# A change to a kernel

A Trainium2 kernel in raw Bass. Each change is traced through the code before it is run; then its result is given, and at the end why.

## The inputs

From the reference program:

~~~python
kernel_name = 'mk_decoder_preln_d1_seqx_r4_97a3f2'
~~~

The reference program's inputs, by name, type and shape:

~~~text
x: float32 [32, 112, 256]
ctx_1024: float32 [32, 375, 256]
L0_attn_wq: float32 [256, 8, 128]
L0_attn_wk: float32 [256, 8, 128]
L0_attn_wv: float32 [256, 8, 128]
L0_attn_wo: float32 [8, 128, 256]
L0_ffn_w1: float32 [1024, 256]
L0_ffn_b1: float32 [1024]
L0_ffn_w2: float32 [256, 1024]
L0_ffn_b2: float32 [256]
~~~

## The kernel

This version passes the check below. Parts that the changes do not touch are left out, as marked.

~~~python
from contextlib import ExitStack
from typing import Any, NamedTuple
import numpy as np
import concourse.bass as bass
from concourse import mybir
F32 = mybir.dt.float32
F16 = mybir.dt.float16
F32R = mybir.dt.float32r
BF16 = mybir.dt.bfloat16
I16 = mybir.dt.int16
I32 = mybir.dt.int32
ACT = mybir.ActivationFunctionType
ALU = mybir.AluOpType
AX_X = mybir.AxisListType.X
P = 128
BANK = 512
SLOTS = 4
UNROLL = 4
LN_EPS, RMS_EPS = 1e-5, 1e-6
QK_SCALE = 1.0 / 128.0
QK_LIFT = 32.0
GELU_C0 = float(np.sqrt(2.0 / np.pi))
GELU_C1 = GELU_C0 * 0.044715
ACT_FRAC, W_FRAC = 16.0, 64.0
Q_MIN, Q_MAX = -128.0, 127.0
ROTARY_BASE = 2500
W_PEAK = 2.0 ** -15
W_FLOOR = 1e-33
TURN = (1, 0, 2, 3)
V_DROP = 16.0
EXPONENT = 0x7F800000
class Batch(NamedTuple):
    off: int
    def plus(self, d):
        return Batch(self.off + d)
    def inside(self, total):
        return 0 <= self.off < total
    def has(self, d):
        return self.off >= d
    @property
    def at(self):
        return slice(self.off, self.off + 1)
def done(j):
    return j.off + 1
def landed_once(j):
    return 16 * (j.off + 1)
def landed(j):
    return 16 * (j.off // SLOTS) + 16
def is_first(j):
    return j.off == 0
def decoder_layer(nc, x, ctx_rows, ctx_cols, wq, wk, wv, wo, w1_cols, b1, w2_cols, b2, tables, out):
    B, T, M = x.shape
    S = ctx_rows.shape[1]
    _, H, D = wq.shape
    HD = H * D
    F = b1.shape[0]
    MC = M // P
    FC = F // P
    SC = 3
    SP = S // SC
    HH = H // 2
    HALF = D // 2
    VW = D + 1
    OH = BANK // VW
    assert S == SC * SP and D == P and HH * T <= BANK and SP <= P and B % SLOTS == 0 and T % 16 == 0
    with ExitStack() as stack:
        def sb(name, shape, dt=F32):
            return stack.enter_context(nc.sbuf_tensor(name, shape, dt))
        def sem(name):
            return stack.enter_context(nc.semaphore(name))
# ... lines 71 to 130 left out
        xn2 = sb("xn2", [T, M])
# ... lines 132 to 147 left out
        psum = stack.enter_context(nc.psum_tensor("psum", [P, 8, BANK], F32))
# ... lines 149 to 175 left out
        y1_added, y2_added, y_ready, x2_done, x2_stats_done, x2_rstd_done = map(sem, ("y1_added", "y2_added", "y_ready", "x2_done", "x2_stats_done", "x2_rstd_done"))
        xn2_done, xn2T_ready, xn2T_copied, h_ready, h_squared, h_u_done = map(sem, ("xn2_done", "xn2T_ready", "xn2T_copied", "h_ready", "h_squared", "h_u_done"))
        tanh_done, g_done, ctxout_ready, x3_done, x3_stats_done, x3_rstd_done = map(sem, ("tanh_done", "g_done", "ctxout_ready", "x3_done", "x3_stats_done", "x3_rstd_done"))
        x3b_done, xq_int_done, xq_done, f0_ready, f1_ready, f0_int_done = map(sem, ("x3b_done", "xq_int_done", "xq_done", "f0_ready", "f1_ready", "f0_int_done"))
        f1_int_done, f0_q_done, f1_q_done, f2_ready, out_done, q_squared = map(sem, ("f1_int_done", "f0_q_done", "f1_q_done", "f2_ready", "out_done", "q_squared"))
# ... lines 181 to 201 left out
            def load_weights():
                sp.wait_ge(w_lo_done, 3 * MC)
                sp.dma_start(w1_raw, w1_cols).then_inc(w1_in, 16)
                sp.dma_start(w2_raw, w2_cols).then_inc(w2_in, 16)
            def load_ctxT(j):
                sp.dma_start(ctxT[:, j.off % 2], ctx_cols[j.at].rearrange("o (c p) s -> (o p) c s", p=P)).then_inc(
                    ctxT_landed[j.off % SLOTS], 16)
            def transpose_xq(j):
                sp.wait_ge(xq_done, done(j))
                sp.dma_start_transpose(xqT[:, :, :], xq[:, :]).then_inc(xqT_landed, 16)
            def load_x(j):
                if j.off < 2:
                    return
                if j.has(4):
                    sp.wait_ge(x2_done, done(j.plus(-4)))
                sp.dma_start(x_in[:, j.off % SLOTS, :], x[j.at].rearrange("o t m -> (o t) m")).then_inc(x_landed[j.off % SLOTS], 16)
            def transpose_k(j):
                sp.wait_ge(k_lo_done, done(j))
                sp.dma_start_transpose(qkT[:, 1], qk16[:, 1].rearrange("t l n -> t (l n)")).then_inc(kT_landed, 16)
            def store_out(j):
                if j.off >= B - 2:
                    sp.wait_ge(out_done, done(j))
                sp.dma_start(out[j.at].rearrange("o t m -> (o t) m"), y_out[:, j.off % SLOTS, :]).then_inc(out_stored[j.off % SLOTS], 16)
            def transpose_q(j):
                sp.wait_ge(q_lo_done, done(j))
                sp.dma_start_transpose(qkT[:, 0], qk16[:, 0].rearrange("t l n -> t (l n)")).then_inc(qT_landed, 16)
            def transpose_o(j):
                sp.wait_ge(o_lo_done, done(j))
                sp.dma_start_transpose(oT16[:, :, :], o16[:, :, :].rearrange("t l n -> t (l n)")).then_inc(oT_landed, 16)
            def load_ctx(j):
                sp.dma_start(ctx_in[:, j.off % 2], ctx_rows[j.at].rearrange("o (p c) m -> (o p) c m", c=SC)).then_inc(
                    ctx_landed[j.off % SLOTS], 16)
            def transpose_x(j):
                sp.wait_ge(xn_lo_done, done(j))
                if j.has(1):
                    sp.wait_ge(v1_ready, done(j.plus(-1)))
                sp.dma_start_transpose(xT16[:, :, :], xn16[:, :, :].rearrange("t l n -> t (l n)")).then_inc(xT_landed, 16)
            def body(i):
                a, c, d, e, g, i = (Batch(i + 3), Batch(i + 1), Batch(i - 0), Batch(i - 1), Batch(i - 3), Batch(i - 5))
                if e.inside(B):
                    load_ctxT(e)
                if g.inside(B):
                    transpose_xq(g)
                if a.inside(B):
                    load_x(a)
                if c.inside(B):
                    if c.off == 0:
                        load_weights()
                    transpose_k(c)
                if i.inside(B):
                    store_out(i)
                if c.inside(B):
                    transpose_q(c)
                if d.inside(B):
                    transpose_o(d)
                if e.inside(B):
                    load_ctx(e)
                if a.inside(B):
                    transpose_x(a)
# ... lines 261 to 273 left out
            def carry_wait():
                pool.tensor_tensor(pool_cell[:, :], pool_cell[:, :], pool_cell[:, :], ALU.mult)
            def root_weights():
                for n in TURN:
                    pool.wait_ge(w_sq_done, TURN.index(n) + 1)
                    pool.tensor_tensor(w_root[:, n:n + 1], w_sq[:, n:n + 1], nhalf[:, 0:1], ALU.pow).then_inc(w_root_done, 1)
            def variance_x(j):
                pool.wait_ge(x_stats_done, done(j))
                pool.tensor_tensor(ve[0][:, :], mv[0][:, 1:2], ln_eps[:, :], ALU.add).then_inc(x_var_done, 1)
            def add_b2(j):
                if j.has(1):
                    pool.wait_ge(out_done, done(j.plus(-1)))
                pool.tensor_tensor(x3b[:, :], x3[:, :], b2_rows[:, :], ALU.add).then_inc(x3b_done, 1)
            def root_x(j):
                pool.wait_ge(x_var_done, done(j))
                pool.tensor_tensor(rstd[0][:, :], ve[0][:, :], nhalf[0:T, 0:1], ALU.pow).then_inc(x_rstd_done, 1)
            def turn_k(j):
                pool.wait_ge(k_sin_done, done(j))
                pool.tensor_tensor(turn_c[:, 1, :], turn_c[:, 1, :], turn_s[:, 1, :], ALU.add).then_inc(k_turned, 1)
            def rms_root_k(j):
                pool.wait_ge(k_summed, done(j))
                if is_first(j):
                    pool.wait_ge(eps_done, TURN.index(1) + 1)
                pool.tensor_tensor(ms[:, 1, :], ss[:, 1, :], rms_eps[:, 1, :], ALU.add).then_inc(k_ms_done, 1)
                pool.wait_ge(k_ms_done, done(j))
                pool.tensor_tensor(rms[:, 1, :], ms[:, 1, :], nhalf[0:T, 0:H], ALU.pow).then_inc(k_rms_done, 1)
            def mask_later_keys(j):
                pool.wait_ge(exp_done, done(j))
                carry_wait()
                p = p_sb.rearrange("k (h t) -> k h t", h=H)
                pool.affine_select(out=p, in_=p, compare_op=ALU.is_ge, fill=0.0, base=0,
                                   pattern=[[0, H], [1, T]], channel_multiplier=-1).then_inc(p_done, 1)
            def root_x3(j):
                pool.wait_ge(x3_stats_done, done(j))
                pool.tensor_tensor(rstd[2][:, :], ve[2][:, :], nhalf[0:T, 0:1], ALU.pow).then_inc(x3_rstd_done, 1)
            def rms_root_q(j):
                pool.wait_ge(q_summed, done(j))
                if is_first(j):
                    pool.wait_ge(eps_done, TURN.index(0) + 1)
                pool.tensor_tensor(ms[:, 0, :], ss[:, 0, :], rms_eps[:, 0, :], ALU.add).then_inc(q_ms_done, 1)
                pool.wait_ge(q_ms_done, done(j))
                pool.tensor_tensor(rms[:, 0, :], ms[:, 0, :], nhalf[0:T, 0:H], ALU.pow).then_inc(q_rms_done, 1)
            def root_x2(j):
                pool.wait_ge(x2_stats_done, done(j))
                pool.tensor_tensor(ve[1][:, :], mv[1][:, 1:2], ln_eps[:, :], ALU.add).then_inc(x2_var_done, 1)
                pool.wait_ge(x2_var_done, done(j))
                pool.tensor_tensor(rstd[1][:, :], ve[1][:, :], nhalf[0:T, 0:1], ALU.pow).then_inc(x2_rstd_done, 1)
            def body(i):
                a, b, c, d, f, g = (Batch(i + 3), Batch(i + 2), Batch(i + 1), Batch(i - 0), Batch(i - 2), Batch(i - 3))
                if a.inside(B):
                    variance_x(a)
                if g.inside(B):
                    add_b2(g)
                if a.inside(B):
                    root_x(a)
                    if a.off == 0:
                        root_weights()
                if b.inside(B):
                    turn_k(b)
                    rms_root_k(b)
                if c.inside(B):
                    mask_later_keys(c)
                if f.inside(B):
                    root_x3(f)
                if b.inside(B):
                    rms_root_q(b)
                if d.inside(B):
                    root_x2(d)
# ... lines 342 to 344 left out
        def _(dve):
            def fixed(out_, in_):
                return dve.tensor_scalar(out_, in_, Q_MAX, Q_MIN, ALU.min, ALU.max)
            def heads(ap):
                return ap.rearrange("t (h d) -> t h d", h=H)
            def turn_cos(w, ps):
                return dve.tensor_tensor(turn_c[:, w, :].rearrange("t (b h d) -> t b h d", b=2, d=D),
                                         ps.rearrange("t b (h d) -> t b h d", d=D),
                                         cos_t[:, :].unsqueeze(1).unsqueeze(1).broadcast_to([T, 2, HH, D]), ALU.mult)
            def turn_sin(w, ps):
                halves = ps.rearrange("t b (h two f) -> t (b h) two f", two=2, f=HALF)[:, :, ::-1, :]
                table = sin_t[:, :].rearrange("t (two f) -> t two f", two=2).unsqueeze(1).broadcast_to([T, H, 2, HALF])
                return dve.tensor_tensor(turn_s[:, w, :].rearrange("t (h two f) -> t h two f", two=2, f=HALF), halves, table, ALU.mult)
            def bound_weights(n):
                dve.wait_ge(w_summed, TURN.index(n) + 1)
                dve.tensor_scalar(w_sq[:, n:n + 1], w_sum_ps[:, n:n + 1], W_FLOOR, None, ALU.max).then_inc(w_sq_done, 1)
            def lift_weights(n):
                dve.wait_ge(w_root_done, TURN.index(n) + 1)
                dve.tensor_scalar(w_lift[:, n:n + 1].bitcast(I32), w_root[:, n:n + 1].bitcast(I32), EXPONENT, None,
                                  ALU.bitwise_and).then_inc(w_lift_done, 1)
                dve.wait_ge(w_lift_done, TURN.index(n) + 1)
                lift = w_lift[0:T, n:n + 1]
                if n < 2:
                    if n == TURN[0]:
                        dve.wait_ge(const_done, 6)
                    dve.tensor_scalar(rms_eps[:, n, :], eps_0[:, :], lift, lift, ALU.mult, ALU.mult).then_inc(eps_done, 1)
            def split_projection(n):
                for c in range(MC):
                    dve.wait_ge(w_hi_done, TURN.index(n) * MC + c + 1)
                    dve.scalar_tensor_tensor(out=wqkv[:, 1, c, n, :], in0=w_raw[:, c, n, :], scalar=w_lift[:, n:n + 1],
                                             in1=wqkv[:, 0, c, n, :], op0=ALU.mult, op1=ALU.subtract).then_inc(w_lo_done, 1)
            def split_wo():
                dve.wait_ge(wo_done, 1)
                dve.scalar_tensor_tensor(out=wo16[:, 1, :, :], in0=wo_raw[:, :, :], scalar=w_lift[:, 3:4], in1=wo16[:, 0, :, :],
                                         op0=ALU.mult, op1=ALU.subtract).then_inc(wo_done, 1)
                dve.tensor_scalar(o_unit[:, :], w_lift[0:T, 2:3], w_lift[0:T, 3:4], 1.0 / V_DROP,
                                  ALU.mult, ALU.mult).then_inc(o_unit_done, 1)
                dve.wait_ge(o_unit_done, 1)
                dve.reciprocal(y_unit[:, :], o_unit[:, :]).then_inc(y_unit_done, 1)
            def prepare_projections():
                one, two, three = TURN[0:3]
                bound_weights(one)
                bound_weights(two)
                lift_weights(one)
                lift_weights(two)
                split_projection(one)
                bound_weights(three)
                lift_weights(three)
                split_projection(two)
                split_projection(three)
                dve.wait_ge(table_in, 32)
            def prepare_wo():
                bound_weights(3)
                lift_weights(3)
                split_wo()
            def clip_weights(n):
                dve.wait_ge(w_int_done, n + 1)
                dst = (w1T[:, :, :, :].rearrange("p m c f -> p (m c f)"), w2T[:, :, :].rearrange("p c m -> p (c m)"))[n]
                fixed(dst, (w1_int[:, :], w2_int[:, :])[n]).then_inc(w_q_done, 1)
            def fixed_biases():
                dve.wait_ge(b_in, 32)
                dve.tensor_scalar(b1_int[:, :], b1_raw[:, :], W_FRAC, None, ALU.mult).then_inc(b_int_done, 1)
                dve.tensor_scalar(b2_int[:, :], b2_raw[:, :], W_FRAC, None, ALU.mult).then_inc(b_int_done, 1)
                dve.wait_ge(b_int_done, 2)
                fixed(b1_clip[:, :], b1_int[:, :]).then_inc(b_clip_done, 1)
                fixed(b2_clip[:, :], b2_int[:, :]).then_inc(b_clip_done, 1)
                dve.wait_ge(b_clip_done, 2)
                dve.tensor_scalar(b1_col[:, :], b1_clip[:, :], ACT_FRAC / W_FRAC, None, ALU.mult).then_inc(b_done, 1)
                dve.tensor_scalar(b2_rows[:, :], b2_clip[:, :], 1.0 / W_FRAC, None, ALU.mult).then_inc(b_done, 1)
            def invert_sums(j):
                dve.wait_ge(o_ready, done(j))
                full = H // OH
                rest = H - full * OH
                for ps, hs, nb in ((o_ps[:, 0:full, :], slice(0, full * OH), full),
                                   (o_ps[:, full:full + 1, 0:rest * VW], slice(full * OH, H), 1)):
                    last = dve.reciprocal(rden[:, hs].rearrange("t (b h) -> t b h", b=nb).unsqueeze(3),
                                          ps.rearrange("t b (h e) -> t b h e", e=VW)[:, :, :, D:VW])
                last.then_inc(rden_done, 1)
            def stats_x2(j):
                dve.wait_ge(x2_done, done(j))
                dve.bn_stats(stat[1][:, :], x2[:, j.off % 2, :]).then_inc(x2_bn_done, 1)
                dve.wait_ge(x2_bn_done, done(j))
                dve.memset(wait_cell[:, 1:2], 0.0)
                dve.bn_aggr(mv[1][:, :], stat[1][:, :]).then_inc(x2_stats_done, 1)
            def split_q(j):
                dve.wait_ge(q_hi1_done, done(j))
                for h in range(H):
                    at = slice(h * D, (h + 1) * D)
                    last = dve.scalar_tensor_tensor(out=qk16[:, 0, 1, at], in0=turn_c[:, 0, at], scalar=rms[:, 0, h:h + 1],
                                                    in1=qk16[:, 0, 0, at], op0=ALU.mult, op1=ALU.subtract)
                last.then_inc(q_lo_done, 1)
            def normalise_x2(j):
                dve.wait_ge(x2_rstd_done, done(j))
                dve.tensor_scalar(xn2[:, :], x2[:, j.off % 2, :], mv[1][:, 0:1], rstd[1][:, 0:1], ALU.subtract, ALU.mult).then_inc(xn2_done, 1)
            def stats_x(j):
                dve.wait_ge(x_landed[j.off % SLOTS], landed(j))
                dve.bn_stats(stat[0][:, :], x_in[:, j.off % SLOTS, :]).then_inc(x_bn_done, 1)
                dve.wait_ge(x_bn_done, done(j))
                dve.memset(wait_cell[:, 0:1], 0.0)
                dve.bn_aggr(mv[0][:, :], stat[0][:, :]).then_inc(x_stats_done, 1)
            def residual_out(j):
                dve.wait_ge(f2_ready, done(j))
                if j.has(4):
                    dve.wait_ge(out_stored[(j.plus(-4)).off % SLOTS], landed(j.plus(-4)))
                if j.off == B - 1:
                    dve.wait_ge(x3b_done, done(j))
                dve.scalar_tensor_tensor(out=y_out[:, j.off % SLOTS, :], in0=f2_ps, scalar=1.0 / (ACT_FRAC * W_FRAC),
                                         in1=x3b[:, :], op0=ALU.mult, op1=ALU.add).then_inc(out_done, 1)
            def split_o(j):
                dve.wait_ge(o_hi_done, done(j))
                dve.tensor_tensor(o16[:, 1, :], on[:, :], o16[:, 0, :], ALU.subtract).then_inc(o_lo_done, 1)
            def turn_cos_k(j):
                dve.wait_ge(k_squared, done(j))
                turn_cos(1, k_ps).then_inc(k_cos_done, 1)
            def turn_sin_k(j):
                turn_sin(1, k_ps).then_inc(k_sin_done, 1)
            def residual_ctx(j):
                dve.wait_ge(ctxout_ready, done(j))
                if j.has(1):
                    dve.wait_ge(x3b_done, done(j.plus(-1)))
                dve.scalar_tensor_tensor(out=x3[:, :], in0=ctx_ps, scalar=0.5, in1=x2[:, j.off % 2, :], op0=ALU.mult, op1=ALU.add).then_inc(x3_done, 1)
            def sum_squares_k(j):
                dve.tensor_reduce(ss[:, 1, :], heads(sq[:, 1, :]), AX_X, ALU.add).then_inc(k_summed, 1)
            def turn_cos_q(j):
                dve.wait_ge(q_squared, done(j))
                if 1 <= j.off <= 4:
                    dve.wait_ge(q_lo_done, done(j.plus(-1)))
                turn_cos(0, q_ps).then_inc(q_cos_done, 1)
            def normalise_x(j):
                dve.wait_ge(x_rstd_done, done(j))
                dve.tensor_scalar(xn1[:, :], x_in[:, j.off % SLOTS, :], mv[0][:, 0:1], rstd[0][:, 0:1],
                                  ALU.subtract, ALU.mult).then_inc(xn_done, 1)
            def stats_x3(j):
                dve.wait_ge(x3_done, done(j))
                dve.bn_stats(stat[2][:, :], x3[:, :]).then_inc(x3_bn_done, 1)
                dve.wait_ge(x3_bn_done, done(j))
                dve.memset(wait_cell[:, 2:3], 0.0)
                dve.bn_aggr(mv[2][:, :], stat[2][:, :]).then_inc(x3_mv_done, 1)
                dve.wait_ge(x3_mv_done, done(j))
                dve.tensor_scalar(ve[2][:, :], mv[2][:, 1:2], LN_EPS, 1.0 / ACT_FRAC ** 2, ALU.add, ALU.mult).then_inc(x3_stats_done, 1)
            def gelu_inner(j):
                dve.wait_ge(h_squared, done(j))
                dve.scalar_tensor_tensor(out=h_t[:, :], in0=h_sq[:, :], scalar=GELU_C0, in1=h_ps, op0=ALU.add, op1=ALU.mult).then_inc(h_u_done, 1)
            def clip_hidden1(j):
                if j.off >= B - 2:
                    dve.wait_ge(f1_int_done, done(j))
                dve.tensor_scalar(f_q[:, 1 * FC // 2:2 * FC // 2, :].rearrange("p c t -> p (c t)"),
                                  f_int[:, 1 * FC // 2 * T:2 * FC // 2 * T], Q_MAX, None, ALU.min).then_inc(f1_q_done, 1)
            def split_xn(j):
                dve.wait_ge(xn_hi_done, done(j))
                dve.tensor_tensor(xn16[:, 1, :], xn1[:, :], xn16[:, 0, :], ALU.subtract).then_inc(xn_lo_done, 1)
            def sum_squares_q(j):
                dve.tensor_reduce(ss[:, 0, :], heads(sq[:, 0, :]), AX_X, ALU.add).then_inc(q_summed, 1)
            def turn_sin_q(j):
                turn_sin(0, q_ps).then_inc(q_sin_done, 1)
            def quantise_x3(j):
                dve.wait_ge(x3_rstd_done, done(j))
                dve.tensor_scalar(xq_int[:, :], x3[:, :], mv[2][:, 0:1], rstd[2][:, 0:1], ALU.subtract, ALU.mult).then_inc(xq_int_done, 1)
            def turn_q(j):
                dve.wait_ge(q_sin_done, done(j))
                dve.tensor_tensor(turn_c[:, 0, :], turn_c[:, 0, :], turn_s[:, 0, :], ALU.add).then_inc(q_turned, 1)
            def clip_hidden0(j):
                if j.off >= B - 4:
                    dve.wait_ge(f0_int_done, done(j))
                dve.tensor_scalar(f_q[:, 0 * FC // 2:1 * FC // 2, :].rearrange("p c t -> p (c t)"),
                                  f_int[:, 0 * FC // 2 * T:1 * FC // 2 * T], Q_MAX, None, ALU.min).then_inc(f0_q_done, 1)
            def clip_x3(j):
                dve.wait_ge(xq_int_done, done(j))
                fixed(xq[:, :], xq_int[:, :]).then_inc(xq_done, 1)
            def gelu_outer(j):
                dve.wait_ge(tanh_done, done(j))
                dve.scalar_tensor_tensor(out=g[:, :], in0=h_t[:, :], scalar=1.0, in1=h_ps, op0=ALU.add, op1=ALU.mult).then_inc(g_done, 1)
            def residual_attention(j):
                dve.wait_ge(y0_added, done(j))
                if is_first(j):
                    dve.wait_ge(y_unit_done, 1)
                dve.scalar_tensor_tensor(out=x2[:, j.off % 2, :], in0=y_ps, scalar=y_unit[:, 0:1], in1=x_in[:, j.off % SLOTS, :],
                                         op0=ALU.mult, op1=ALU.add).then_inc(x2_done, 1)
            def split_k(j):
                dve.wait_ge(k_hi0_done, done(j))
                dve.tensor_tensor(qk16[:, 1, 1, :], kn[:, :], qk16[:, 1, 0, :], ALU.subtract).then_inc(k_lo_done, 1)
            def body(i):
                b, c, d, e, f, g, h, i = (Batch(i + 2), Batch(i + 1), Batch(i - 0), Batch(i - 1), Batch(i - 2), Batch(i - 3), Batch(i - 4), Batch(i - 5))
                if e.inside(B):
                    invert_sums(e)
                if f.inside(B):
                    stats_x2(f)
                if d.inside(B):
                    split_q(d)
                    if d.off == 0:
                        clip_weights(0)
                        clip_weights(1)
                        fixed_biases()
                if f.inside(B):
                    normalise_x2(f)
                if b.inside(B):
                    stats_x(b)
                if i.inside(B):
                    residual_out(i)
                if e.inside(B):
                    split_o(e)
                if c.inside(B):
                    if c.off == 0:
                        prepare_wo()
                    turn_cos_k(c)
                    turn_sin_k(c)
                if g.inside(B):
                    residual_ctx(g)
                if c.inside(B):
                    sum_squares_k(c)
                    turn_cos_q(c)
                if b.inside(B):
                    normalise_x(b)
                if g.inside(B):
                    stats_x3(g)
                if f.inside(B):
                    gelu_inner(f)
                if h.inside(B):
                    clip_hidden1(h)
                if b.inside(B):
                    split_xn(b)
                    if b.off == 0:
                        prepare_projections()
                if c.inside(B):
                    sum_squares_q(c)
                    turn_sin_q(c)
                if g.inside(B):
                    quantise_x3(g)
                if c.inside(B):
                    turn_q(c)
                if h.inside(B):
                    clip_hidden0(h)
                if g.inside(B):
                    clip_x3(g)
                if f.inside(B):
                    gelu_outer(f)
                if e.inside(B):
                    residual_attention(e)
                if c.inside(B):
                    split_k(c)
            for i in range(-3, B + 5):
                body(i)
        @block.scalar
        def _(act):
            def copy(dst, src):
                return act.activation(dst, src, ACT.Copy)
            def square_projection(n):
                for c in range(MC):
                    act.wait_ge(qkv_in[n * MC + c], 16)
                    act.activation(wqkv[:, 0, c, n, :].bitcast(BF16), w_raw[:, c, n, :], ACT.Square, scale=W_PEAK,
                                   accum_out=w_sum[:, n, c:c + 1]).then_inc(w_squared, 1)
            def round_projection(n):
                for c in range(MC):
                    act.wait_ge(w_lift_done, TURN.index(n) + 1)
                    act.activation(wqkv[:, 0, c, n, :], w_raw[:, c, n, :], ACT.Copy, scale=w_lift[:, n:n + 1]).then_inc(w_hi_done, 1)
            def prepare_projections():
                one, two, three = TURN[0:3]
                square_projection(one)
                square_projection(two)
                round_projection(one)
                square_projection(three)
                round_projection(two)
                round_projection(three)
            def prepare_wo():
                act.wait_ge(wo_in, 16)
                for c in range(MC):
                    act.activation(wo16[:, 0, c * HH:(c + 1) * HH, :].bitcast(BF16), wo_raw[:, c * HH:(c + 1) * HH, :], ACT.Square,
                                   scale=W_PEAK, accum_out=w_sum[:, 3, c:c + 1]).then_inc(w_squared, 1)
                act.wait_ge(w_lift_done, 4)
                act.activation(wo16[:, 0, :, :], wo_raw[:, :, :], ACT.Copy, scale=w_lift[:, 3:4]).then_inc(wo_done, 1)
            def round_weights(n):
                act.wait_ge((w1_in, w2_in)[n], 16)
                act.activation((w1_int[:, :], w2_int[:, :])[n], (w1_raw, w2_raw)[n], ACT.Copy, scale=W_FRAC).then_inc(w_int_done, 1)
            def square_h(j):
                act.wait_ge(h_ready, done(j))
                act.activation(h_sq[:, :], h_ps, ACT.Square, scale=GELU_C1 ** 0.5).then_inc(h_squared, 1)
            def relu0(j):
                if j.off >= B - 2:
                    act.wait_ge(f0_ready, done(j))
                if is_first(j):
                    act.wait_ge(b_done, 2)
                for c in range(0 * FC // 2, 1 * FC // 2):
                    last = act.activation(f_int[:, c * T:(c + 1) * T], f0_ps[:, (c % (FC // 2)) * T:(c % (FC // 2) + 1) * T],
                                          ACT.Relu, bias=b1_col[:, c:c + 1], scale=1.0 / W_FRAC)
                last.then_inc(f0_int_done, 1)
            def round_xn(j):
                act.wait_ge(xn_done, done(j))
                copy(xn16[:, 0, :], xn1[:, :]).then_inc(xn_hi_done, 1)
            def softmax_exp(j):
                act.wait_ge(s_ready, done(j))
                act.activation(p_sb[:, :].rearrange("k (b n) -> k b n", b=2), s_ps, ACT.Exp, scale=QK_SCALE / QK_LIFT ** 2).then_inc(exp_done, 1)
            def tanh_h(j):
                act.wait_ge(h_u_done, done(j))
                act.activation(h_t[:, :], h_t[:, :], ACT.Tanh).then_inc(tanh_done, 1)
            def scale_k1(j):
                act.wait_ge(k_rms_done, done(j))
                for h in range(1 * HH, 2 * HH):
                    last = act.activation(kn[:, h * D:(h + 1) * D], turn_c[:, 1, h * D:(h + 1) * D],
                                          ACT.Copy, scale=rms[:, 1, h:h + 1])
                last.then_inc(k_normed1, 1)
            def scale_k0(j):
                for h in range(0 * HH, 1 * HH):
                    last = act.activation(kn[:, h * D:(h + 1) * D], turn_c[:, 1, h * D:(h + 1) * D],
                                          ACT.Copy, scale=rms[:, 1, h:h + 1])
                last.then_inc(k_normed0, 1)
            def round_k0(j):
                act.wait_ge(k_normed0, done(j))
                copy(qk16[:, 1, 0, :], kn[:, :]).then_inc(k_hi0_done, 1)
            def round_q0(j):
                act.wait_ge(q_turned, done(j))
                act.wait_ge(q_rms_done, done(j))
                for h in range(0 * HH, 1 * HH):
                    last = act.activation(qk16[:, 0, 0, h * D:(h + 1) * D], turn_c[:, 0, h * D:(h + 1) * D],
                                          ACT.Copy, scale=rms[:, 0, h:h + 1])
                last.then_inc(q_hi0_done, 1)
            def round_q1(j):
                for h in range(1 * HH, 2 * HH):
                    last = act.activation(qk16[:, 0, 0, h * D:(h + 1) * D], turn_c[:, 0, h * D:(h + 1) * D],
                                          ACT.Copy, scale=rms[:, 0, h:h + 1])
                last.then_inc(q_hi1_done, 1)
            def normalise_o1(j):
                act.wait_ge(rden_done, done(j))
                for h in range(1 * HH, 2 * HH):
                    last = act.activation(on[:, h * D:(h + 1) * D], o_ps[:, h // OH, (h % OH) * VW:(h % OH) * VW + D],
                                          ACT.Copy, scale=rden[:, h:h + 1])
                last.then_inc(o1_normed, 1)
            def normalise_o0(j):
                for h in range(0 * HH, 1 * HH):
                    last = act.activation(on[:, h * D:(h + 1) * D], o_ps[:, h // OH, (h % OH) * VW:(h % OH) * VW + D],
                                          ACT.Copy, scale=rden[:, h:h + 1])
                last.then_inc(o0_normed, 1)
            def round_o(j):
                act.wait_ge(o0_normed, done(j))
                copy(o16[:, 0, :], on[:, :]).then_inc(o_hi_done, 1)
            def square_k(j):
                act.wait_ge(k_ready, done(j))
                act.activation(sq[:, 1, :].rearrange("t (b n) -> t b n", b=2), k_ps, ACT.Square,
                               scale=1.0 / (D ** 0.5 * QK_LIFT)).then_inc(k_squared, 1)
            def copy_v1(j):
                copy(v_sb[:, 1 * HH:2 * HH, 0:D], v1_ps.rearrange("t (h d) -> t h d", d=D)).then_inc(v1_copied, 1)
            def copy_v0(j):
                copy(v_sb[:, 0 * HH:1 * HH, 0:D], v0_ps.rearrange("t (h d) -> t h d", d=D)).then_inc(v0_copied, 1)
            def square_q(j):
                act.wait_ge(q_ready, done(j))
                act.activation(sq[:, 0, :].rearrange("t (b n) -> t b n", b=2), q_ps, ACT.Square,
                               scale=1.0 / (D ** 0.5 * QK_LIFT)).then_inc(q_squared, 1)
            def copy_xn2T(j):
                act.wait_ge(xn2T_ready, done(j))
                copy(xn2T[:, :, :].rearrange("p c t -> p (c t)"), xn2T_ps).then_inc(xn2T_copied, 1)
            def relu1(j):
                act.wait_ge(f1_ready, done(j))
                if is_first(j):
                    act.wait_ge(b_done, 2)
                for c in range(1 * FC // 2, 2 * FC // 2):
                    last = act.activation(f_int[:, c * T:(c + 1) * T], f1_ps[:, (c % (FC // 2)) * T:(c % (FC // 2) + 1) * T],
                                          ACT.Relu, bias=b1_col[:, c:c + 1], scale=1.0 / W_FRAC)
                last.then_inc(f1_int_done, 1)
            def body(i):
                c, d, e, f, g, h, i = (Batch(i + 1), Batch(i - 0), Batch(i - 1), Batch(i - 2), Batch(i - 3), Batch(i - 4), Batch(i - 5))
                if g.inside(B):
                    square_h(g)
                if i.inside(B):
                    relu0(i)
                if c.inside(B):
                    round_xn(c)
                    if c.off == 0:
                        prepare_projections()
                if e.inside(B):
                    softmax_exp(e)
                if g.inside(B):
                    tanh_h(g)
                if d.inside(B):
                    scale_k1(d)
                    scale_k0(d)
                    round_k0(d)
                    round_q0(d)
                    round_q1(d)
                if e.inside(B):
                    normalise_o1(e)
                    normalise_o0(e)
                    round_o(e)
                if c.inside(B):
                    if c.off == 0:
                        prepare_wo()
                    square_k(c)
                if d.inside(B):
                    copy_v1(d)
                    copy_v0(d)
                    if d.off == 0:
                        round_weights(0)
                        round_weights(1)
                if c.inside(B):
                    square_q(c)
                if f.inside(B):
                    copy_xn2T(f)
                if h.inside(B):
                    relu1(h)
            for i in range(-3, B + 5):
                body(i)
        @block.tensor
        def _(pe):
            def sum_weights(n):
                turn = TURN.index(n)
                if turn == 0:
                    pe.wait_ge(const_done, 6)
                else:
                    pe.wait_ge(w_sq_done, turn)
                pe.wait_ge(w_squared, (turn + 1) * MC)
                for c in range(MC):
                    last = pe.matmul(w_sum_ps[:, n:n + 1], ones_pp[:, :], w_sum[:, n, c:c + 1], start=c == 0, stop=c == MC - 1)
                last.then_inc(w_summed, 1)
            def project(w, n, dst, j):
                for c in range(MC):
                    if is_first(j):
                        pe.wait_ge(w_lo_done, TURN.index(w) * MC + c + 1)
                    cols = slice(n * BANK, (n + 1) * BANK)
                    hi, lo = xT16[:, c, :], xT16[:, MC + c, :]
                    pe.matmul(dst, hi, wqkv[:, 0, c, w, cols], start=c == 0, stop=False)
                    pe.matmul(dst, hi, wqkv[:, 1, c, w, cols], start=False, stop=False)
                    last = pe.matmul(dst, lo, wqkv[:, 0, c, w, cols], start=False, stop=c == MC - 1)
                return last
            def project_out(heads, j, first, last):
                if is_first(j):
                    pe.wait_ge(wo_done, 2)
                for h in heads:
                    pe.matmul(y_ps, oT16[:, h, :], wo16[:, 0, h, :], start=first and h == heads[0], stop=False)
                    pe.matmul(y_ps, oT16[:, h, :], wo16[:, 1, h, :], start=False, stop=False)
                    product = pe.matmul(y_ps, oT16[:, H + h, :], wo16[:, 0, h, :], start=False, stop=last and h == heads[-1])
                return product
            def transpose_rows(dst, src):
                for c in range(MC):
                    last = pe.transpose(dst[:, c * T:(c + 1) * T], src[:, c * P:(c + 1) * P], ident[0:T, 0:T])
                return last
            def out_units(j):
                if j.plus(2).inside(B):
                    pe.wait_ge(g_done, done(j.plus(2)))
                if j.off >= B - 2:
                    pe.wait_ge(f0_q_done, done(j))
                for c in range(FC):
                    last = pe.matmul(f2_ps, f_q[:, c, :], w2T[:, c, :], start=c == 0, stop=c == FC - 1)
                last.then_inc(f2_ready, 1)
            def project_k(j):
                pe.wait_ge(xT_landed, landed_once(j))
                if j.has(3):
                    pe.wait_ge(x2_done, done(j.plus(-3)))
                project(1, 0, k_ps[:, 0, :], j)
                project(1, 1, k_ps[:, 1, :], j).then_inc(k_ready, 1)
            def project_q(j):
                if j.has(2):
                    pe.wait_ge(o0_normed, done(j.plus(-2)))
                if j.off == 1:
                    pe.wait_ge(q_sin_done, done(j.plus(-1)))
                project(0, 0, q_ps[:, 0, :], j)
                project(0, 1, q_ps[:, 1, :], j).then_inc(q_ready, 1)
            def ctx_out(j):
                pe.wait_ge(ctx_landed[j.off % SLOTS], landed(j))
                if j.plus(3).inside(B):
                    pe.wait_ge(v1_copied, done(j.plus(3)))
                for c in range(SC):
                    last = pe.matmul(ctx_ps, g[:, c * T:(c + 1) * T], ctx_in[:, j.off % 2, c, :], start=c == 0, stop=c == SC - 1)
                last.then_inc(ctxout_ready, 1)
            def transpose_xn2(j):
                if j.has(3):
                    pe.wait_ge(out_done, done(j.plus(-3)))
                if j.off < 3:
                    pe.wait_ge(xn2_done, done(j))
                if is_first(j):
                    pe.wait_ge(ident_in, 16)
                transpose_rows(xn2T_ps, xn2).then_inc(xn2T_ready, 1)
            def hidden_units1(j):
                pe.wait_ge(xqT_landed, landed_once(j))
                if j.plus(4).inside(B):
                    pe.wait_ge(v0_copied, done(j.plus(4)))
                if is_first(j):
                    pe.wait_ge(w_q_done, 2)
                for c in range(1 * FC // 2, 2 * FC // 2):
                    for m in range(MC):
                        last = pe.matmul(f1_ps[:, (c % (FC // 2)) * T:(c % (FC // 2) + 1) * T], w1T[:, m, c, :], xqT[:, m, :],
                                         start=m == 0, stop=m == MC - 1)
                last.then_inc(f1_ready, 1)
            def hidden_units0(j):
                if j.off == 28:
                    pe.wait_ge(o0_normed, done(j.plus(3)))
                if is_first(j):
                    pe.wait_ge(w_q_done, 2)
                for c in range(0 * FC // 2, 1 * FC // 2):
                    for m in range(MC):
                        last = pe.matmul(f0_ps[:, (c % (FC // 2)) * T:(c % (FC // 2) + 1) * T], w1T[:, m, c, :], xqT[:, m, :],
                                         start=m == 0, stop=m == MC - 1)
                last.then_inc(f0_ready, 1)
            def ctx_hidden(j):
                pe.wait_ge(xn2T_copied, done(j))
                pe.wait_ge(ctxT_landed[j.off % SLOTS], landed(j))
                for c in range(SC):
                    for m in range(MC):
                        last = pe.matmul(h_ps[:, c * T:(c + 1) * T], ctxT[:, j.off % 2, m, c * SP:(c + 1) * SP], xn2T[:, m, :],
                                         start=m == 0, stop=m == MC - 1)
                last.then_inc(h_ready, 1)
            def scores(j):
                pe.wait_ge(qT_landed, landed_once(j))
                pe.wait_ge(kT_landed, landed_once(j))
                if j.plus(1).inside(B):
                    pe.wait_ge(k_sin_done, done(j.plus(1)))
                for h in range(H):
                    dst = s_ps[:, h // HH, (h % HH) * T:(h % HH + 1) * T]
                    q_hi, q_lo, k_hi, k_lo = qkT[:, 0, h, :], qkT[:, 0, H + h, :], qkT[:, 1, h, :], qkT[:, 1, H + h, :]
                    pe.matmul(dst, k_hi, q_hi, start=True, stop=False)
                    pe.matmul(dst, k_hi, q_lo, start=False, stop=False)
                    last = pe.matmul(dst, k_lo, q_hi, start=False, stop=True)
                last.then_inc(s_ready, 1)
            def project_v0(j):
                if j.has(5):
                    pe.wait_ge(f1_int_done, done(j.plus(-5)))
                if 1 <= j.off <= 2:
                    pe.wait_ge(v0_copied, done(j.plus(-1)))
                project(2, 0, v0_ps, j).then_inc(v0_ready, 1)
            def project_v1(j):
                if j.has(4):
                    pe.wait_ge(x3_done, done(j.plus(-4)))
                project(2, 1, v1_ps, j).then_inc(v1_ready, 1)
            def project_out1(j):
                pe.wait_ge(oT_landed, landed_once(j))
                if j.plus(1).inside(B):
                    pe.wait_ge(exp_done, done(j.plus(1)))
                project_out(range(2, 4), j, first=True, last=False).then_inc(y1_added, 1)
            def project_out3(j):
                project_out(range(6, 8), j, first=False, last=False).then_inc(y_ready, 1)
            def project_out2(j):
                project_out(range(4, 6), j, first=False, last=False).then_inc(y2_added, 1)
            def project_out0(j):
                project_out(range(0, 2), j, first=False, last=True).then_inc(y0_added, 1)
            def weigh_values(j):
                pe.wait_ge(p_done, done(j))
                if j.plus(1).inside(B):
                    pe.wait_ge(q_sin_done, done(j.plus(1)))
                for h in range(H):
                    at = (h % OH) * VW
                    last = pe.matmul(o_ps[:, h // OH, at:at + VW], p_sb[:, h * T:(h + 1) * T], v_sb[:, h, :],
                                     start=h % OH == 0, stop=h % OH == OH - 1 or h == H - 1, skip_group_check=True)
                last.then_inc(o_ready, 1)
            def body(i):
                a, b, c, d, e, f, g = (Batch(i + 3), Batch(i + 2), Batch(i + 1), Batch(i - 0), Batch(i - 1), Batch(i - 2), Batch(i - 3))
                if g.inside(B):
                    out_units(g)
                if a.inside(B):
                    if a.off == 0:
                        sum_weights(1)
                        sum_weights(0)
                        sum_weights(2)
                    project_k(a)
                    if a.off == 0:
                        sum_weights(3)
                    project_q(a)
                if e.inside(B):
                    ctx_out(e)
                if d.inside(B):
                    if d.off == 0:
                        pe.wait_ge(w_sq_done, 4)
                    transpose_xn2(d)
                if f.inside(B):
                    hidden_units1(f)
                    hidden_units0(f)
                if d.inside(B):
                    ctx_hidden(d)
                if b.inside(B):
                    scores(b)
                if a.inside(B):
                    project_v0(a)
                    project_v1(a)
                if c.inside(B):
                    project_out1(c)
                    project_out3(c)
                    project_out2(c)
                    project_out0(c)
                if b.inside(B):
                    weigh_values(b)
            for i in range(-3, B + 5):
                body(i)
def tables_of(T, D):
    half = D // 2
    freqs = np.power(np.float32(ROTARY_BASE), -np.arange(half, dtype=np.float32) / np.float32(half)).astype(np.float32)
    rad = (np.arange(T, dtype=np.float32)[:, None] * freqs[None, :]).astype(np.float32)
    cos, sin = np.cos(rad), np.sin(rad)
    rows = np.zeros((P + 2 * T, P), np.float32)
    rows[0:P] = np.eye(P, dtype=np.float32)
    rows[P:P + T] = np.concatenate([cos, cos], axis=1)
    rows[P + T:] = np.concatenate([-sin, sin], axis=1)
    return rows
def columns_of(ctx_1024, w1, w2):
    B, S, M = ctx_1024.shape
    F = w1.shape[0]
    ctx_cols = ctx_1024.reshape(B, S // 3, 3, M).transpose(0, 3, 2, 1).reshape(B, M, S)
    w1_cols = w1.reshape(P, F // P, M // P, P).transpose(3, 2, 1, 0).reshape(P, F * M // P)
    w2_cols = w2.reshape(M, P, F // P).transpose(1, 2, 0).reshape(P, F * M // P)
    return ctx_cols, w1_cols, w2_cols
def kernel(x, ctx_1024, L0_attn_wq, L0_attn_wk, L0_attn_wv, L0_attn_wo, L0_ffn_w1, L0_ffn_b1, L0_ffn_w2, L0_ffn_b2):
    from concourse import bacc
    from concourse.bass_utils import run_bass_kernel_spmd
    nc = bacc.Bacc("TRN2", target_bir_lowering=False, num_devices=1)
    ctx_cols, w1_cols, w2_cols = columns_of(np.asarray(ctx_1024), np.asarray(L0_ffn_w1), np.asarray(L0_ffn_w2))
    given = {"x": x, "ctx_rows": ctx_1024, "ctx_cols": ctx_cols, "wq": L0_attn_wq, "wk": L0_attn_wk, "wv": L0_attn_wv, "wo": L0_attn_wo,
             "w1": w1_cols, "b1": L0_ffn_b1, "w2": w2_cols, "b2": L0_ffn_b2,
             "tables": tables_of(x.shape[1], L0_attn_wq.shape[2])}
    arrays = {f"in_{n}": np.ascontiguousarray(a) for n, a in given.items()}
    args = [nc.dram_tensor(n, a.shape, mybir.dt.from_np(a.dtype), kind="ExternalInput").ap() for n, a in arrays.items()]
    out = nc.dram_tensor("out_y", x.shape, F32, kind="ExternalOutput").ap()
    decoder_layer(nc, *args, out)
    result = run_bass_kernel_spmd(nc, [arrays], core_ids=[0])
    return result.results[0]["out_y"]
~~~

## The check

Each version is built for the chip and then run in the instruction-level simulator with its race detector on. The run must end, and the outputs must be finite and agree with the reference within bounds. A version can fail by a data race, a semaphore race, a deadlock, NaN or inf, wrong values, a read of memory that it has not written, or a refusal by the build. The simulator fills memory that was never written with NaN and refuses most reads of bytes that still belong to an earlier tile.

## Change 1, to the kernel above

~~~diff
--- before.py
+++ after.py
@@ -527,8 +527,11 @@
                 b, c, d, e, f, g, h, i = (Batch(i + 2), Batch(i + 1), Batch(i - 0), Batch(i - 1), Batch(i - 2), Batch(i - 3), Batch(i - 4), Batch(i - 5))
                 if e.inside(B):
                     invert_sums(e)
+                last_x2 = f.off == B - 1
                 if f.inside(B):
                     stats_x2(f)
+                    if last_x2:
+                        residual_out(i)
                 if d.inside(B):
                     split_q(d)
                     if d.off == 0:
@@ -539,7 +542,7 @@
                     normalise_x2(f)
                 if b.inside(B):
                     stats_x(b)
-                if i.inside(B):
+                if i.inside(B) and not last_x2:
                     residual_out(i)
                 if e.inside(B):
                     split_o(e)
@@ -798,6 +801,8 @@
                 project(0, 1, q_ps[:, 1, :], j).then_inc(q_ready, 1)
             def ctx_out(j):
                 pe.wait_ge(ctx_landed[j.off % SLOTS], landed(j))
+                if j.off == B - 1:
+                    pe.wait_ge(g_done, done(j))
                 if j.plus(3).inside(B):
                     pe.wait_ge(v1_copied, done(j.plus(3)))
                 for c in range(SC):
@@ -884,6 +889,9 @@
                 last.then_inc(o_ready, 1)
             def body(i):
                 a, b, c, d, e, f, g = (Batch(i + 3), Batch(i + 2), Batch(i + 1), Batch(i - 0), Batch(i - 1), Batch(i - 2), Batch(i - 3))
+                last_ctx = e.off == B - 1
+                if last_ctx:
+                    ctx_out(e)
                 if g.inside(B):
                     out_units(g)
                 if a.inside(B):
@@ -895,7 +903,7 @@
                     if a.off == 0:
                         sum_weights(3)
                     project_q(a)
-                if e.inside(B):
+                if e.inside(B) and not last_ctx:
                     ctx_out(e)
                 if d.inside(B):
                     if d.off == 0:
@@ -911,12 +919,15 @@
                 if a.inside(B):
                     project_v0(a)
                     project_v1(a)
+                last_values = b.off == B - 1
                 if c.inside(B):
                     project_out1(c)
                     project_out3(c)
+                    if last_values:
+                        weigh_values(b)
                     project_out2(c)
                     project_out0(c)
-                if b.inside(B):
+                if b.inside(B) and not last_values:
                     weigh_values(b)
             for i in range(-3, B + 5):
                 body(i)
~~~

### Trace

1. The diff, hunk by hunk.
 - DVE `body`, top: `last_x2 = f.off == B - 1`; on that trip `residual_out(i)` comes right after `stats_x2(f)`. It touches `f2_ps`, `x3b`, `y_out`, `f2_ready`, `out_stored`, `out_done`.
 - DVE `body`, below: the old call is skipped on that trip.
 - PE `ctx_out`: an extra wait, `g_done` at `done(B-1)`, for the last batch.
 - PE `body`, top: `ctx_out(e)` moves ahead of `out_units(g)` when e is B-1 (trip B). It touches `ctx_ps`, `g`, `ctx_in`, `ctxout_ready`.
 - PE `body`, middle: the old call is skipped on that trip.
 - PE `body`, end: when b is B-1 (trip B-3), `weigh_values(b)` goes between `project_out3(c)` and `project_out2(c)`. It touches `o_ps`, `p_sb`, `v_sb`, `o_ready`, and the order relative to `y0_added`.

2. Numbers. The line `if j.off == 28: pe.wait_ge(o0_normed, done(j.plus(3)))` suggests B = 32; B is kept symbolic, with 32 in brackets. On DVE, `last_x2` holds on trip B+1 (33): f = B-1 (31), g = B-2 (30), h = B-3 (29), i = B-4 (28). Batches b to e are outside. Since i is B-4 there, `residual_out` is called with a valid batch, once. The count of `out_done` stays one per batch.

3. Inputs of the moved `residual_out(B-4)`. It waits `f2_ready` at B-3 (29), which PE raises in `out_units(B-4)` on PE trip B-1. It also waits `out_stored` for batch B-8. It has no wait on `x3b_done`, since that wait is only for B-1. Is `x3b` of batch B-4 ready? On DVE trip B, `residual_ctx(B-3)` did `dve.wait_ge(x3b_done, done(j.plus(-1)))`, i.e. batch B-4, earlier on the same queue. That read is closed.

4. What else did the old place of `residual_out` supply? Old order on a DVE trip i: `normalise_x2(i-2)`, `stats_x(i+2)`, `residual_out(i-5)`. So `out_done` at `done(i-5)` came after the write of `xn2` for batch i-2. Who uses that? PE `transpose_xn2(j)`:
 `if j.has(3): pe.wait_ge(out_done, done(j.plus(-3)))`
 `if j.off < 3: pe.wait_ge(xn2_done, done(j))`
 For j ≥ 3 no wait on `xn2_done` is made. The RAW edge on `xn2` rests wholly on `out_done` of batch j-3.

5. Trips by hand.
 - j = 0: `xn2_done` ≥ 1 is waited directly.
 - j = 10: PE waits `out_done` ≥ 8 (batch 7). DVE trip 12 runs `normalise_x2(10)` and then `residual_out(7)`; the eighth increment comes behind the write of `xn2`. Closed.
 - j = B-1 (31): PE waits `out_done` ≥ B-3 (29), raised by `residual_out(28)`. On DVE trip 33 the new order is `stats_x2(31)`, `residual_out(28)`, and only then `normalise_x2(31)`. The increment now precedes the write of `xn2` for batch 31.

6. Does another edge still carry `normalise_x2(B-1)` to the PE before `transpose_xn2(B-1)`? PE trip B-1 runs `out_units(B-4)`, which waits `g_done` for batch B-2. That is `gelu_outer(B-2)` on DVE trip B, one trip before the write. `f0_q_done` is waited only for j ≥ B-2, so not for B-4. Batches a, b and c are outside on that trip (c is B). `ctx_out(B-2)` waits `ctx_landed`, and its `v1_copied` wait is off because B+1 is outside; the new `g_done` wait is only for B-1. Then comes `transpose_xn2(B-1)` with `out_done`. Every earlier PE trip waits for DVE work at or before this. Nothing reaches `normalise_x2(B-1)`.

7. How the race plays out. `xn2` is one buffer, `sb("xn2", [T, M])`, with no batch index. As soon as `residual_out(28)` completes, PE may read `xn2` through `pe.transpose(dst[...], src[...], ident...)`, while DVE is still to run `dve.tensor_scalar(xn2[:, :], ...)`, which also waits for `x2_rstd_done`. The engines are independent and ordered only by semaphores, as the Trainium skill's overview "Trainium Architecture — The Big Picture" says. The read and the write are unordered; PE could take rows of batch 30. This holds on every schedule, since the edge is simply gone.

8. Can the run stall before reaching that point? `weigh_values(B-1)` waits `p_done` of B-1, which follows `exp_done` of B-1; `project_out1(B-2)` already waits that same `exp_done`. The Pool mask for B-1 is on Pool trip B-2. Before it, Pool has `add_b2(B-5)` waiting `out_done` of B-6, given on DVE trip B-1 ahead of `residual_attention(B-2)`, the DVE wait that needs `y0_added`. No cycle.

9. `oT16` under the moved `weigh_values`. `project_out2(B-2)` and `project_out0(B-2)` still read `oT16` after `o_ready` of B-1. Could `transpose_o(B-1)` overwrite it? It waits `o_lo_done` of B-1, from `split_o(B-1)` on DVE trip B. `residual_attention(B-2)` on DVE trip B-1 waits `y0_added` of B-2 first. Closed. The bank placement of `o_ps` and `y_ps` is in left-out lines. Both open groups would have to share a bank to clear each other, yet `residual_attention` reads `y_ps` while later values may be in `o_ps`; the printed lines show no sharing.

10. The moved `ctx_out(B-1)` on PE trip B. It waits `g_done` of B-1, from DVE trip B+1. That trip needs `f2_ready` of B-4, `ctxout_ready` of B-2 and `h_ready` of B-1, all from PE trip B-1, and `f0_int_done` of B-3 from ACT trip B+2, which follows `square_h(B-1)` and needs nothing from PE trip B. On Pool, `root_x3(B-2)` sits on trip B behind `add_b2(B-3)`, which waits `out_done` of B-4, given earlier on DVE trip B+1. No cycle. The old `ctx_ps` was read by `residual_ctx(B-2)`, ahead of `gelu_outer(B-1)` on DVE, so the new wait covers that WAR. `g` is covered by the same wait.

11. Weighing. Deadlock is ruled out for the printed waits, and the PE moves close on `g_done` and `y0_added`. The DVE move removes the only edge from `normalise_x2(B-1)` to `transpose_xn2(B-1)`. Stale values could follow, but the race detector should meet the unordered read and write of `xn2` first. The forecast is a data race on `xn2` in the last batch.

Verdict before the run: it fails with a data race (chance of passing: 3 in 100).

### Result

The version failed with a data race.

~~~text
RaceCondition: Single-core race (core 0)
WRITE(xn2) without proper synchronization with prior op READ(xn2) which is PE instruction #3990, but this WRITE is only synchronized with PE instructions through #3986.
Prior Instruction I-10098 :  PE Matmult wait:S[out_done]>=29 out=[dt.float32@psum_set+1024:[[4096, 128], [1, 112]]] in=[dt.float32@ident_set:[[128, 112], [1, 112]], dt.float32@xn2_set:[[256, 112], [1, 128]]] start_tensor_calc=True stop_tensor_calc=True is_transpose=True tile_size=(128, 128) tile_position=(0, 0) 
Current Instruction I-3551 : DVE TensorScalarPtr wait:S[x2_rstd_done]>=32 out=[dt.float32@xn2_set:[[256, 112], [1, 256]]] in=[dt.float32@x2_set+256:[[512, 112], [1, 256]], dt.float32@mv1_set:[[2, 112], [1, 1]], dt.float32@rstd1_set:[[1, 112], [1, 1]]] op0=AluOpType.subtract reverse0=False op1=AluOpType.mult reverse1=False apply_transpose=False is_tensor_scalar_addr=False is_scalar_tensor_tensor=False is_tensor_tensor_scan=False negate_second_output=False  update:S[xn2_done]++1
~~~

## Trying a fix

Steps 4 to 7 found this: the PE transpose behind `out_done` >= 29 reads `xn2`, while DVE writes it behind `x2_rstd_done` >= 32. Batch B-1 needs a direct `xn2_done` wait in `transpose_xn2`; that keeps the early `residual_out`.

~~~diff
--- before.py
+++ after.py
@@ -812,5 +812,5 @@
                 if j.has(3):
                     pe.wait_ge(out_done, done(j.plus(-3)))
-                if j.off < 3:
+                if j.off < 3 or j.off == B - 1:
                     pe.wait_ge(xn2_done, done(j))
                 if is_first(j):
~~~

`xn2_done` rises once per batch, so `done(B-1)` is 32 and comes only after the last write of `xn2`. DVE needs `f2_ready` 29 first, and PE raises it before this wait; the old `out_done` edge also stood behind that write, so no new cycle arises. The remaining risk is a second fault from the moved `weigh_values` or `ctx_out`, whose PSUM places are in left-out lines; their waits appear sufficient. Chance of passing: 88 in 100.

The patched version passed the check.

The run confirms that one added wait suffices in the simulator; the patched version was not run on a chip. The patch cures the fault: the last transpose waits for the write that it reads. It gives up no part of the change and no overlap that was sound, since that transpose always needed the write. The moved `ctx_out` and `weigh_values` passed only together with the rest, so neither is proven alone.

## Why change 1 failed

The rule comes from the code: for batch 3 and later, `transpose_xn2(j)` waits for `out_done` of batch j-3 and not for `xn2_done`, so that increment must come after the write of `xn2`. Before the change, DVE ran `normalise_x2(f)` ahead of `residual_out(i)` on each trip, which kept that order.

A chip would be harmed too. The Trainium skill's "Trainium Architecture — The Big Picture" says that engines synchronise only through semaphores, so PE could transpose the rows of batch 30 or a mix of both (not run).

The trace in hindsight. The forecast was right, and by the true cause. Steps 4, 5 and 6 decided it and hold. The message confirms the pair of accesses, and B = 32, which step 2 had inferred from `if j.off == 28`.

The pass of the patched version bears out, for the simulator, the no-cycle claims of steps 8 and 10. It also shows that the doubt in step 9 over a shared bank, left open because the PSUM layout is left out, led to no failure there. No second fault showed.

To carry over. When an instruction that signals a semaphore is moved earlier on its engine, list every wait on that semaphore and check which other reads and writes, formerly ahead of the increment on that queue, those waits were also covering.
